# A change to a kernel

A Trainium2 kernel in raw Bass. Each change is traced through the code before it is run; then its result is given, and at the end why.

## The inputs

From the reference program:

~~~python
kernel_name = 'mk_prb_d1_jaxref_r4_e2b38f'
~~~

The reference program's inputs, by name, type and shape:

~~~text
L0_attn_hidden_states: float32 [2, 4096, 512]
L0_attn_Wq: float32 [512, 512]
L0_attn_Wk: float32 [512, 512]
L0_attn_Wv: float32 [512, 512]
L0_attn_Wb: float32 [512, 16]
L0_attn_o_norm_weight: float32 [32]
L0_attn_Wo: float32 [512, 512]
L0_ffn_gate_w: float32 [512, 1536]
L0_ffn_up_w: float32 [512, 1536]
L0_ffn_down_w: float32 [1536, 512]
L0_ffn_gate_scale: float32 [1536]
L0_ffn_up_scale: float32 [1536]
L0_ffn_down_scale: float32 [512]
~~~

## The kernel

This version passes the check below. Parts that the changes do not touch are left out, as marked.

~~~python
import concourse.bass as bass
from concourse import mybir
from contextlib import ExitStack
BATCH, LENGTH, DM = 2, 4096, 512
HEADS, DH = 16, 32
INNER = 1536
P = 128
SPAN_B = 256
SPANS = LENGTH // SPAN_B
TOK = BATCH * SPAN_B
TILES = TOK // P
CHUNK = 32
STEPS = SPAN_B // CHUNK
BC = BATCH * STEPS
QUADS = P // DH
MS = HEADS // QUADS
KT_ = DM // P
IC = INNER // P
LN_EPS = O_EPS = 1e-05
TURNS = SPANS
JOB_K, JOB_B, JOB_Q, JOB_V, JOB_WO, JOB_GU, JOB_DN = (0, 2, 5, 7), 4, (1, 3, 6, 8), (9, 10, 11, 12), (13, 14, 15, 16), 17, 41
PROJECTIONS = 13
XT_BANKS = [0, 2, 3, 0]
NEXT_XT_BANK = 0
DENSE, XT_FIRST = 49, 4
XT_AT = {1: 0, 2: 1, 4: 2, 5: 3}
TILED = 32
DONE_UW, DONE_CHAIN = 8, 16
V_STEPS, P_STEPS = 87, 23
FUSE_RING = 4
V_AT = {0: 0, 2: 1, 7: 2, 12: 3}
P_AT = 4
OUT_AT = {16: 0, 20: 1, 23: 2, 25: 3}
SCALE_AT = 8
FUSE_AT = {29: 0, 33: 1, 36: 2, 39: 3, 42: 4, 46: 5, 49: 6, 54: 7, 59: 8}
LOW_BEFORE, LATE_HALVES = 8, 4
VK_FIRST = 32
VK_AT = {ic: range(VK_FIRST + 4 * ic, VK_FIRST + 4 * ic + 4) for ic in range(8)}
APPLY_AT, APPLY_LATE = {2: 1}, {0: 0}
Q_SUM_AT, Q_SUM_FIRST = {3: 0}, {4: 1, 6: 2, 7: 3}
DOWN_FIRST, DOWN_AT = {3: 0, 5: 1}, {6: 2, 7: 3}
NEWTONS = 3
GU_PIECES, PIECES = 2 * KT_, 2 * KT_ + 4
P_PIECES = 2
NORM_BANK = 3
LEAST, STEP_UP = 1.5 * 2.0 ** 14, 2.0 ** 20
FUSE_FIRST_AT = {22: 0, 26: 1, 30: 2, 34: 3, 38: 4, 43: 5, 48: 6, 53: 7, 59: 8}
DOWN_PIECE_AT = {14: 2, 18: 3}
V_SKIPPED, P_SKIPPED = 3, 11
def gate_up_job(half):
    return JOB_GU + half
def bank_of(job):
    return job % 4 if job < JOB_DN + 3 else JOB_DN % 4
FILL_CHAIN = 6
def fill_at(c, half):
    return (2 * c + half) * FILL_CHAIN
def dense_order():
    order = [("job", n) for n in range(JOB_DN)]
    for c in range(STEPS):
        if c in XT_AT:
            order.append(("xt", XT_AT[c]))
        if c % 2:
            order.append(("job", JOB_DN + c // 2))
    return {name: n for n, name in enumerate(order)}
DONE = dense_order()
def delta_block_kernel(nc: bass.Bass, x: bass.AP, wq: bass.AP, wk: bass.AP, wv: bass.AP, wb: bass.AP,
                       onw: bass.AP, wo: bass.AP, gate_w: bass.AP, up_w: bass.AP, down_w: bass.AP,
                       gate_s: bass.AP, up_s: bass.AP, down_s: bass.AP, out: bass.AP):
    F32, F16, BF16, I32 = mybir.dt.float32, mybir.dt.float16, mybir.dt.bfloat16, mybir.dt.int32
    ALU = mybir.AluOpType
    ACT = mybir.ActivationFunctionType
    AX = mybir.AxisListType.X
# ... lines 73 to 75 left out
    with ctx:
        def sb(name, shape, dt=F32):
            return ctx.enter_context(nc.sbuf_tensor(name, shape, dt))
        def sem(name):
            return ctx.enter_context(nc.semaphore(name))
# ... lines 81 to 88 left out
        xt_lo = sb("xt_lo", [P, KT_, TOK], F16)
        f_hi = sb("f_hi", [P, IC, TOK], F16)
        f_lo = sb("f_lo", [P, IC, TOK], F16)
        sg = sb("sg", [P, 2, TOK])
        fuse = sb("fuse", [P, FUSE_RING, TOK])
        kpv = sb("kpv", [P, 3, MS * BC * DH])
        qt = sb("qt", [P, MS * BC, DH])
        kq = sb("kq", [P, MS * BC, 2, CHUNK])
        at = sb("at", [P, 2048])
        mt = sb("mt", [P, 2048])
        outer_v = sb("outer_v", [P, 512])
        outer_p = sb("outer_p", [P, 256])
        state = sb("state", [P, BATCH, MS, DH])
        bt = sb("bt", [P, BC, CHUNK])
        tb = sb("tb", [P, MS, BC])
        beta = sb("beta", [P, MS * BC])
        ssk, ssq, sso = (sb(n, [P, MS * BC]) for n in ("ssk", "ssq", "sso"))
        rk, ro, newton = (sb(n, [P, MS * BC]) for n in ("rk", "ro", "newton"))
        q_scale = sb("q_scale", [P, 1])
        k_least = sb("k_least", [P, 1])
        beta_t, sig_t, kk_t, rkk_t = (sb(n, [P, 2, CHUNK]) for n in ("beta_t", "sig_t", "kk_t", "rkk_t"))
        stats = sb("stats", [P, TILES, 6])
        mv = sb("mv", [P, TILES, 2])
        var_e = sb("var_e", [P, TILES])
        rstd = sb("rstd", [P, TILES])
# ... lines 114 to 134 left out
        D = [ctx.enter_context(nc.psum_tensor(f"D{b}", [P, 512], F32)) for b in range(4)]
        T_all = ctx.enter_context(nc.psum_tensor("T", [P, 4, 512], F32))
        T = [T_all[:, b, :] for b in range(4)]
# ... lines 138 to 161 left out
        def slot(n):
            if n < GU_PIECES:
                return (n, 1) if n < P_PIECES else (n + 2, 1) if n < P_PIECES + 4 else (n, 2)
            return (0, 2, 1, 3)[n - GU_PIECES], (2, 1, 2, 1)[n - GU_PIECES]
        def magnitude(n):
            if n < P_PIECES:
                return stage[2 + n][:, 0:INNER // 2].bitcast(BF16)
            return in_halves(mt if n < GU_PIECES else flat(fuse), 1024)[n % 2]
        def rounded_home(n):
            if n < GU_PIECES:
                return wgu[:, n // 2, (n % 2) * INNER:(n % 2 + 1) * INNER]
            ic = 3 * (n - GU_PIECES)
            return wd[:, ic:ic + 3, :].rearrange("p c d -> p (c d)")
# ... lines 175 to 197 left out
        u_ready, w_ready, r_ready, s_ready = sem("u_ready"), sem("w_ready"), sem("r_ready"), sem("s_ready")
# ... lines 199 to 204 left out
        def at_span(it, turn, per_span, n=0, turns=TURNS):
            return it * (turns * per_span) + (turn * per_span + n)
        block = ctx.enter_context(nc.Block())
        @block.sync
        def _(sp):
            def load_piece(n):
                w, where = stage[slot(n)[0]], stage_loaded[slot(n)[0]]
                if n < GU_PIECES:
                    sp.dma_start(w, (gate_w, up_w)[n % 2][(n // 2) * P:(n // 2 + 1) * P, :]).then_inc(where, 16)
                else:
                    r = 3 * (n - GU_PIECES) * P
                    sp.dma_start(w.rearrange("p (c d) -> p c d", c=3),
                                 down_w[r:r + 3 * P, :].rearrange("(c p) d -> p c d", p=P)).then_inc(where, 16)
            def load_w(n, dst, src):
                sp.dma_start(dst[:, :, :].rearrange("p n d -> p (n d)").rearrange("p (k c) -> p k c", k=KT_),
                             src.rearrange("(k p) c -> p k c", p=P)).then_inc(w_loaded[n], 16)
# ... lines 221 to 236 left out
            load_piece(P_PIECES + 4)
            sp.dma_start(gs[:, :], gate_s.rearrange("(c p) -> p c", p=P), allow_slow_non_contiguous=True).then_inc(small_loaded, 16)
            sp.dma_start(us[:, :], up_s.rearrange("(c p) -> p c", p=P), allow_slow_non_contiguous=True).then_inc(small_loaded, 16)
            sp.dma_start(ds_row[:, :], down_s.partition_broadcast(P)).then_inc(small_loaded, 16)
            sp.wait_ge(v_rounded, 4)
            load_piece(P_PIECES + 5)
            def load_x(span, par, b):
                sp.dma_start(xs[:, par, 2 * b:2 * b + 2, :], x_v[b, span]).then_inc(x_loaded[b], 16)
            def store_y(span, par, b):
                sp.dma_start(out_v[b, span], xs[:, par, 2 * b:2 * b + 2, :]).then_inc(y_stored, 16)
# ... lines 247 to 249 left out
            with sp.Fori(0, (SPANS - 2) // 2) as it:
                for par in range(2):
                    for b in range(BATCH):
                        sp.wait_ge(wo_added, at_span(it, par, TILES, 2 * b + 2, turns=2))
                        sp.nop(nofuse=True)
                        store_y(it * 2 + par, par, b)
                        sp.wait_ge(y_stored, at_span(it, par, 32, 16 * b + 16, turns=2))
                        sp.nop(nofuse=True)
                        load_x(it * 2 + (par + 2), par, b)
            for b in range(BATCH):
                sp.wait_ge(wo_added, TILES * (SPANS - 2) + 2 * b + 2)
                store_y(SPANS - 2, 0, b)
                sp.wait_ge(y_stored, 32 * (SPANS - 2) + 16 * b + 16)
                load_x(0, 0, b)
            sp.wait_ge(wo_added, TILES * SPANS)
            for b in range(BATCH):
                store_y(SPANS - 1, 1, b)
            sp.wait_ge(y_stored, 32 * SPANS)
            for b in range(BATCH):
                sp.wait_ge(x_loaded[b], 16 * (SPANS + 1))
        @block.tensor
        def _(pe):
            def quads(out, lhs, rhs, start=True, shared=False):
                for h in range(QUADS):
                    s = slice(32 * h, 32 * h + 32)
                    last = nc.tensor.matmul(out[s], lhs[s], rhs[s], start=start, stop=True, skip_group_check=shared)
                return last
            def transpose_xn(j, bank):
                for k in range(KT_):
                    last = nc.tensor.transpose(D[bank][:, k * P:(k + 1) * P], xn[:, j, k * P:(k + 1) * P], ident[:, :])
                last.then_inc(dense_done, 1)
            def project_out(j, bank, first=0, end=12, last=False):
                hi, lo = (last_hi, last_lo) if last else (o_hi, o_lo)
                for n in range(first, end):
                    m = n // 3
                    if last and n % 3 == 0:
                        pe.wait_ge(olo_ready, SPANS + m)
                    o_part, w = ((hi, wo_hi), (lo, wo_hi), (hi, wo_lo))[n % 3]
                    ins = nc.tensor.matmul(D[bank][:, :], o_part[:, m, j * P:(j + 1) * P], w[:, m, :],
                                            start=n == 0, stop=n == 11)
                if end == 12:
                    ins.then_inc(dense_done, 1)
            pe.wait_ge(consts, 2)
            for j in range(TILES):
# ... lines 294 to 298 left out
            def all_spans(it=0):
                for turn in range(TURNS):
                    par = turn % 2
                    opening = turn == 0
                    def since(per_span, n=0):
                        return at_span(it, turn, per_span, n)
                    def take(job):
# ... lines 306 to 325 left out
                        else:
                            half = before - JOB_GU
                            pe.wait_ge(f_ready if half % 2 else sg_ready, since(IC, half // 2 + 1))
                        return bank_of(job)
                    def project(job, first=0, end=12):
                        if opening and not first:
                            pe.wait_ge(proj_ready, 2 if job == JOB_K[0] else 5 if job in JOB_V else 3)
# ... lines 333 to 341 left out
                        if n == len(products) - 1:
                            last.then_inc(dense_done, 1 + TILES if opening and job == JOB_V[MS - 1] else 1)
                    def gate_up(half, first=0, end=KT_):
                        bank = bank_of(gate_up_job(half)) if first else take(gate_up_job(half))
                        ic, side = divmod(half, 2)
                        c = side * INNER + ic * P
                        for k in range(first, end):
                            nc.tensor.matmul(D[bank][:, :], wgu[:, k, c:c + P], xt_hi[:, k, :], start=k == 0, stop=False)
                            last = nc.tensor.matmul(D[bank][:, :], wgu[:, k, c:c + P], xt_lo[:, k, :],
                                                    start=False, stop=k == KT_ - 1)
                        if end == KT_:
                            last.then_inc(dense_done, 1)
                    def gram(g):
                        pe.wait_ge(kwide_ready, since(MS, g // 2 + 1))
# ... lines 356 to 362 left out
                        for n in range(8):
                            both = kq_flat.rearrange("p (n t) -> p n t", t=2 * CHUNK)[:, 8 * g + n, :]
                            last = quads(T[g % 4][:, 64 * n:64 * n + 64], both[:, 0:CHUNK], both)
                        last.then_inc(tiled_done, 1)
                    pe.wait_ge(xt_lo_ready, since(TILES, TILES))
                    for job in range(5):
# ... lines 369 to 377 left out
                    if opening:
                        pe.wait_ge(kwide_ready, MS)
                        for n in range(GU_PIECES):
                            pe.wait_ge(sq_ready, n + 1)
                            for c in range(IC):
                                last = nc.tensor.matmul(D[NORM_BANK][:, 12 * n + c:12 * n + c + 1], squares[n][:, c * P:(c + 1) * P], ones[:, :],
                                                        start=True, stop=True)
                            last.then_inc(norms_full, 1)
                    gram(4)
                    gram(5)
# ... lines 388 to 393 left out
                    if not opening:
                        pe.wait_ge(olo_ready, since(1))
                        for j in range(TILES):
                            project_out(j, take(JOB_WO[j]))
                    for half in range(2 * IC - LATE_HALVES):
                        gate_up(half)
                    def down(j, first, end):
                        bank = bank_of(JOB_DN + j) if first else take(JOB_DN + j)
                        for n in range(first, end):
                            ic = n // 2
                            if j == 0 and (n == first or n % 2 == 0):
                                pe.wait_ge(flo_ready, since(IC, ic + 1))
                            if j == 0 and n == 0:
                                pe.wait_ge(wd_ready, 1)
                            last = nc.tensor.matmul(D[bank][:, :], (f_hi, f_lo)[n % 2][:, ic, j * P:(j + 1) * P], wd[:, ic, :],
                                                    start=n == 0, stop=n == 2 * IC - 1)
                        if end == 2 * IC:
                            last.then_inc(dense_done, 1)
                    def fill(first):
                        down(first // 24, first % 24, first % 24 + FILL_CHAIN)
                    if opening:
                        pe.wait_ge(ffn_ready, 1)
                    pe.wait_ge(kt_ready, since(MS, MS))
                    pe.wait_ge(vk_ready, since(1, 1))
                    for g in range(8):
                        pe.wait_ge(tt_ready, since(2, g // 4 + 1))
                        if g < 4:
                            pe.wait_ge(m_ready, since(2, 2))
                            pe.wait_ge(p_ready, since(2, 2))
                        else:
                            pe.wait_ge(u_ready, since(8, g - 3))
                        pe.nop(nofuse=True)
                        for n in range(8):
                            pc = 8 * g + n
                            last = quads(T[g % 4][:, 64 * n:64 * n + 64], tt[:, pc // 32, :, pc % 32], kpv[:, 1:3, pc * DH:(pc + 1) * DH])
                        last.then_inc(tiled_done, 1)
                        gate_up(2 * IC - LATE_HALVES + g // 2, 2 * (g % 2), 2 * (g % 2) + 2)
                    def transpose_next(j):
                        pe.wait_ge(xn_ready, since(TILES, TILES + j + 1))
                        pe.wait_ge(*((f_ready, since(IC, IC)) if j == 0 else (xt_lo_ready, since(TILES, TILES + j))))
                        transpose_xn(j, NEXT_XT_BANK)
                    for c in range(STEPS):
                        if c == 0:
                            pe.wait_ge(w_ready, since(8, 8))
                        pe.wait_ge(s_ready, since(STEPS, c))
                        pe.wait_ge(*((o_ready, since(STEPS, c - 1)) if c >= 2 else (u_ready, since(8, 8))))
                        pe.nop(nofuse=True)
                        for b in range(BATCH):
                            for m in range(MS):
                                pc = m * BC + b * STEPS + c
                                last = quads(T[2 * (c % 2) + b][:, 96 * m:96 * m + 64], state[:, b, m, :],
                                             kq_flat[:, 64 * pc:64 * pc + 64], start=m == 0, shared=True)
                        last.then_inc(tiled_done, 1)
                        fill(fill_at(c, 0))
                        if c in XT_AT:
                            transpose_next(XT_AT[c])
                        pe.wait_ge(r_ready, since(STEPS, c + 1))
                        pe.nop(nofuse=True)
                        for b in range(BATCH):
                            for m in range(MS):
                                pc = m * BC + b * STEPS + c
                                last = quads(T[2 * (c % 2) + b][:, 96 * m + 32:96 * m + 96], vt[:, pc, :],
                                             kpv[:, 0:2, pc * DH:(pc + 1) * DH], start=False, shared=True)
                        last.then_inc(tiled_done, 1)
                        fill(fill_at(c, 1))
            all_spans()
            pe.wait_ge(dn_ready, TILES * SPANS)
            pe.wait_ge(xt_lo_ready, TILES * (SPANS + 1))
            for j in range(TILES):
                project_out(j, j, last=True)
        @block.scalar
        def _(act):
            def evacuate_xt(j, bank):
                nc.scalar.activation(xt_hi[:, :, j * P:(j + 1) * P], D[bank][:, :].rearrange("p (k n) -> p k n", k=KT_),
                                     ACT.Copy).then_inc(xt_hi_ready, 1)
            act.dma_start(wb_raw[:, :, :], wb.rearrange("(k p) c -> p k c", p=P)).then_inc(w_loaded[3], 16)
            for h in range(QUADS):
                act.dma_start(onw4[32 * h:32 * h + 32, :], onw.rearrange("(d o) -> d o", o=1), allow_slow_non_contiguous=True).then_inc(onw_loaded, 16)
            def magnitude_of(n):
                where, uses = slot(n)
                act.wait_ge(stage_loaded[where], 16 * uses)
                if P_PIECES + 2 <= n < GU_PIECES:
                    act.wait_ge(v_rounded, n - P_PIECES - 1)
                elif GU_PIECES <= n < GU_PIECES + 2:
                    act.wait_ge(v_rounded, 5)
                elif n >= GU_PIECES + 2:
                    act.wait_ge(wd_rounded, n - GU_PIECES - 1)
                nc.scalar.activation(magnitude(n), stage[where], ACT.Abs, scale=STEP_UP).then_inc(magnitude_ready, 1)
# ... lines 482 to 486 left out
            magnitude_of(P_PIECES)
            act.wait_ge(onw_loaded, 16 * QUADS)
            act.wait_ge(w_loaded[4], 16)
            nc.scalar.activation(pt[:, :, :], pt[:, :, :], ACT.Identity, scale=onw4[:, :]).then_inc(onw_done, 1)
# ... lines 491 to 499 left out
            def square_of(n):
                if n < P_PIECES:
                    act.wait_ge(p_rounded, n + 1)
                    act.wait_ge(proj_ready, 3)
                else:
                    act.wait_ge(v_rounded, (n if n < 6 else 7) - P_PIECES + 1)
                    act.wait_ge(proj_ready, 4 if n in (4, 5) else 3)
                nc.scalar.activation(squares[n], rounded_home(n), ACT.Square).then_inc(sq_ready, 1)
            def all_spans(it=0):
                for turn in range(TURNS):
                    par = turn % 2
                    def since(per_span, n=0):
                        return at_span(it, turn, per_span, n)
                    def full(name):
                        act.wait_ge(dense_done, since(DENSE, XT_FIRST + DONE[name] + 1))
# ... lines 515 to 518 left out
                    def evacuate_k(m):
                        full(("job", JOB_K[m]))
                        bank = bank_of(JOB_K[m])
                        nc.scalar.activation(kq[:, m * BC:(m + 1) * BC, 0, :], D[bank][:, :].rearrange("p (n t) -> p n t", t=CHUNK),
                                             ACT.Copy).then_inc(kwide_ready, 1)
                    def evacuate_q(m):
                        full(("job", JOB_Q[m]))
                        bank = bank_of(JOB_Q[m])
                        nc.scalar.activation(kq[:, m * BC:(m + 1) * BC, 1, :], D[bank][:, :].rearrange("p (n t) -> p n t", t=CHUNK),
                                             ACT.Copy).then_inc(qwide_ready, 1)
                    def square_q(m):
                        act.wait_ge(f_ready, since(IC, IC))
                        act.wait_ge(flo_ready, since(IC, IC))
                        nc.scalar.activation(q_sqs[m].rearrange("p (n t) -> p n t", t=CHUNK), kq[:, m * BC:(m + 1) * BC, 1, :],
                                             ACT.Square, scale=w_inv[:, 0:1]).then_inc(q_sq, 1)
                    def beta_tanh():
                        act.wait_ge(b_summed, since(1, 1))
                        nc.scalar.activation(tb[:, :, :], tb[:, :, :], ACT.Tanh, scale=w_inv[:, 3:4]).then_inc(tb_ready, 1)
# ... lines 537 to 573 left out
                    def values_by_k(n):
                        v_problem = vt[:, n, :]
                        return nc.scalar.activation(v_problem, v_problem, ACT.Identity, scale=rk[:, n:n + 1])
                    def high_part(ic):
                        act.wait_ge(f_ready, since(IC, ic + 1))
                        nc.scalar.activation(f_hi[:, ic, :], fuse[:, ic % FUSE_RING, :], ACT.Copy).then_inc(fhi_ready, 1)
                    def silu_gate(ic):
                        full(("job", gate_up_job(2 * ic)))
                        if ic >= 2:
                            act.wait_ge(f_ready, since(IC, ic - 1))
                        nc.scalar.activation(sg[:, ic % 2, :], D[bank_of(gate_up_job(2 * ic))][:, :], ACT.Silu,
                                             scale=gs[:, ic:ic + 1]).then_inc(sg_ready, 1)
                    def copy_u(g):
                        act.wait_ge(w_ready, since(8, g + 1))
                        nc.scalar.activation(vt[:, 8 * g:8 * g + 8, :],
                                             T[g % 4][:, :].rearrange("p (n a d) -> p n a d", n=8, a=2)[:, :, 1, :],
                                             ACT.Copy).then_inc(u_ready, 1)
# ... lines 591 to 595 left out
                    for ic in range(early):
# ... lines 597 to 601 left out
                        if opening and ic >= 4:
# ... lines 603 to 605 left out
                            if row == IC - 1:
                                ins.then_inc(wd_ready, 1)
                    scaled.then_inc(vk_ready, 1)
                    high_part(early - 1)
# ... lines 610 to 628 left out
            act.wait_ge(o_ready, STEPS * SPANS)
            groups = [slice(m * TOK, (m + 1) * TOK) for m in range(MS)]
            for group in groups:
                nc.scalar.activation(mt[:, group], o_wide[:, group], ACT.Square, scale=q_scale[:, :]).then_inc(o_sq, 1)
            for m in range(MS):
                act.wait_ge(on_ready, SPANS + m)
                nc.scalar.activation(last_hi[:, m, :], o_wide[:, groups[m]], ACT.Copy).then_inc(ohi_ready, 1)
        @block.gpsimd
        def _(pool):
            nc.gpsimd.memset(ident[:, :], 0.0).then_inc(consts, 1)
            pool.wait_ge(consts, 1)
            nc.gpsimd.affine_select(out=ident[:, :], in_=ident[:, :], compare_op=ALU.not_equal, fill=1.0, base=0,
                                    pattern=[[-1, P]], channel_multiplier=1).then_inc(consts, 1)
            nc.gpsimd.memset(neg_half[:, :], -0.5)
            nc.gpsimd.memset(pos_half[:, :], 0.5)
            nc.gpsimd.memset(ones[:, :], 1.0)
            nc.gpsimd.memset(causal[:, :], 1.0).then_inc(consts, 1)
            pool.wait_ge(consts, 3)
            for h in range(QUADS):
                c = causal[32 * h:32 * h + 32, :]
                nc.gpsimd.affine_select(out=c, in_=c, compare_op=ALU.is_ge, fill=0.0, base=0,
                                        pattern=[[1, CHUNK]], channel_multiplier=-1).then_inc(consts, 1)
                pool.wait_ge(consts, 4 + h)
            done = [0]
            def one(ins):
                ins.then_inc(set_p, 1)
                done[0] += 1
                pool.wait_ge(set_p, done[0])
            pool.wait_ge(var_ready, 1)
            nc.gpsimd.tensor_tensor(rstd[:, :], var_e[:, :], neg_half[:, 0:TILES], ALU.pow).then_inc(rstd_ready, 1)
            pool.wait_ge(xn_ready, TILES)
            for n in range(P_PIECES):
                w, c = stage[slot(n)[0]], magnitude(n)
                pool.wait_ge(unit_ready, n + 1)
                one(nc.gpsimd.tensor_tensor(w, w, c, ALU.add))
                nc.gpsimd.tensor_tensor(rounded_home(n), w, c, ALU.subtract).then_inc(p_rounded, 1)
            pool.wait_ge(amax_ready, 5)
            nc.gpsimd.partition_all_reduce(amax_all[:, :], amax[:, :], P, bass.bass_isa.ReduceOp.absmax).then_inc(amax_summed, 1)
            def inverse_root(x, y, step, after_last):
                for n in range(NEWTONS):
# ... lines 669 to 680 left out
            def o_norm(it, turn, step, after_last):
                pool.wait_ge(sso_ready, at_span(it, turn, 1))
                inverse_root(sso[:, :], ro[:, :], step, after_last).then_inc(ro_ready, 1)
            def all_spans(it=0):
                for turn in range(TURNS):
                    par = turn % 2
                    def since(per_span, n=0):
                        return at_span(it, turn, per_span, n)
                    opening = turn == 0
                    steps = [0]
                    def step(ins):
                        ins.then_inc(p_step, 1)
                        steps[0] += 1
                    def after_last():
                        pool.wait_ge(p_step, since(P_STEPS, steps[0] - (0 if opening else P_SKIPPED)))
                        pool.nop(nofuse=True)
                    if opening:
                        pool.wait_ge(norms_full, GU_PIECES)
                    else:
                        o_norm(it, turn, step, after_last)
                        pool.wait_ge(olo_ready, since(1))
                    pool.nop(nofuse=True)
                    nc.gpsimd.memset(t_flat, 0.0).then_inc(zero_ready, 1)
                    if opening:
                        pool.wait_ge(bound2_ready, 1)
                        pool.nop(nofuse=True)
                        nc.gpsimd.tensor_tensor(b_b[:, :], b_a[:, :], pos_half[:, :], ALU.pow).then_inc(bound_ready, 1)
                    pool.wait_ge(ssk_ready, since(1, 1))
                    step(inverse_root(ssk[:, :], rk[:, :], step, after_last))
                    after_last()
                    nc.gpsimd.tensor_tensor(rk[:, :], rk[:, :], ssk[:, :], ALU.mult).then_inc(k_norm_ready, 1)
                    assert steps[0] == P_STEPS - (P_SKIPPED if opening else 0), steps
                    for b in range(BATCH):
                        two = slice(2 * b, 2 * b + 2)
                        pool.wait_ge(var_ready, since(BATCH, b + 2))
                        nc.gpsimd.tensor_tensor(rstd[:, two], var_e[:, two], neg_half[:, two], ALU.pow).then_inc(rstd_ready, 1)
                    def add_down(j):
                        pool.wait_ge(dn_ready, since(TILES, j + 1))
                        pool.nop(nofuse=True)
                        nc.gpsimd.tensor_tensor(xs[:, par, j, :], xs[:, par, j, :], fuse[:, j % 2, :], ALU.add).then_inc(acc_ready, 1)
                    for j in range(TILES):
                        add_down(j)
            all_spans()
        @block.vector
        def _(dve):
            def layer_norm_stats(j, par):
                return nc.vector.bn_stats(stats[:, j, :], xs[:, par, j, :])
            def layer_norm_apply(j, par):
                return nc.vector.tensor_scalar(xn[:, j, :], xs[:, par, j, :], mv[:, j, 0:1], rstd[:, j:j + 1],
                                               ALU.subtract, ALU.mult)
            def low_xt(j, bank):
                nc.vector.tensor_tensor(xt_lo[:, :, j * P:(j + 1) * P], D[bank][:, :].rearrange("p (k n) -> p k n", k=KT_),
                                        xt_hi[:, :, j * P:(j + 1) * P], ALU.subtract).then_inc(xt_lo_ready, 1)
            done = [0]
            def one(ins):
                ins.then_inc(set_v, 1)
                done[0] += 1
                dve.wait_ge(set_v, done[0])
            for b in range(BATCH):
                dve.wait_ge(x_loaded[b], 16)
            for j in range(TILES):
                one(layer_norm_stats(j, 0))
            for j in range(TILES):
                one(nc.vector.bn_aggr(mv[:, j, :], stats[:, j, :]))
            nc.vector.tensor_scalar(var_e[:, :], mv[:, :, 1], LN_EPS, None, ALU.add).then_inc(var_ready, 1)
            def rounded(n, done):
                w, c = stage[slot(n)[0]], magnitude(n)
                dve.wait_ge(magnitude_ready, n + 1)
                one(nc.vector.scalar_tensor_tensor(w, c, LEAST, w, ALU.max, ALU.subtract))
                nc.vector.scalar_tensor_tensor(rounded_home(n), c, LEAST, w, ALU.max, ALU.subtract).then_inc(done, 1)
            def unit_of(n):
                dve.wait_ge(magnitude_ready, n + 1)
                nc.vector.tensor_scalar(magnitude(n), magnitude(n), LEAST, None, ALU.max).then_inc(unit_ready, 1)
            def largest(n, src):
                dve.wait_ge(w_loaded[n], 16)
                nc.vector.tensor_reduce(amax[:, n:n + 1], src, AX, ALU.max, apply_absolute_value=True).then_inc(amax_ready, 1)
            one(nc.vector.memset(w_hi[:, :, 3 * DM:], 0.0))
            one(nc.vector.memset(state[:, :, :, :], 0.0))
            nc.vector.memset(ssq[:, :], 1.0).then_inc(ffn_ready, 1)
            unit_of(0)
            dve.wait_ge(rstd_ready, 1)
            for j in range(TILES):
                layer_norm_apply(j, 0).then_inc(xn_ready, 1)
            unit_of(1)
            largest(1, flat(kt))
            largest(0, flat(qt))
            for j in range(TILES):
                dve.wait_ge(xt_hi_ready, j + 1)
                low_xt(j, XT_BANKS[j])
            largest(2, flat(vt))
# ... lines 771 to 789 left out
            for k in range(KT_):
                ins = nc.vector.scalar_tensor_tensor(wb_out[:, k, :, MS:2 * MS], wb_in[:, k], w_scale[:, 3:4],
                                                     wb_out[:, k, :, 0:MS], ALU.mult, ALU.subtract)
            ins.then_inc(proj_ready, 1)
            def low_w(n, src):
                nc.vector.scalar_tensor_tensor(w_lo[:, :, n * DM:(n + 1) * DM],
                                               flat(src).rearrange("p (k c) -> p k c", k=KT_), w_scale[:, n:n + 1],
                                               w_hi[:, :, n * DM:(n + 1) * DM], ALU.mult, ALU.subtract).then_inc(proj_ready, 1)
# ... lines 798 to 809 left out
            def gate_up_bound():
                dve.wait_ge(norms_full, GU_PIECES)
                dve.wait_ge(small_loaded, 48)
                one(nc.vector.tensor_reduce(bound[:, :], D[NORM_BANK][:, 0:2 * IC * KT_].rearrange("p (k c) -> p c k", k=KT_), AX, ALU.add))
                one(nc.vector.tensor_tensor(b_a[:, :], bound[:, 0:IC], bound[:, IC:], ALU.mult))
                for s in (gs, gs, us, us):
                    one(nc.vector.tensor_tensor(b_a[:, :], b_a[:, :], s[:, :], ALU.mult))
                nc.vector.tensor_scalar(b_a[:, :], b_a[:, :], float(DM) ** 2, None, ALU.mult).then_inc(bound2_ready, 1)
            def gate_up_scale():
                dve.wait_ge(bound_ready, 1)
                one(nc.vector.tensor_scalar(b_b[:, :], b_b[:, :], 2.0 ** -60, 2.0 ** 100, ALU.max, ALU.min))
                one(nc.vector.tensor_scalar(b_a[:, :].bitcast(I32), b_b[:, :].bitcast(I32), 0x7F800000, None, ALU.bitwise_and))
                one(nc.vector.tensor_scalar(row_fs[:, :].bitcast(I32), b_a[:, :].bitcast(I32), -1.0, float((254 + 14) << 23), ALU.mult, ALU.add))
                one(nc.vector.tensor_scalar(row_inv[:, :].bitcast(I32), b_a[:, :].bitcast(I32), float(14 << 23), None, ALU.subtract))
                one(nc.vector.tensor_tensor(usf[:, :], us[:, :], row_fs[:, :], ALU.mult))
            def root_guess(x, y):
                return nc.vector.tensor_scalar(y.bitcast(I32), x.bitcast(I32), -0.5, float(0x5F3759DF), ALU.mult, ALU.add)
            def o_sums(it, turn, after, step):
                dve.wait_ge(o_sq, at_span(it, turn, 1))
                after(step(nc.vector.tensor_reduce(sso[:, :], o_sqs, AX, ALU.add, apply_transpose=True)))
                dve.wait_ge(v_step, at_span(it, turn, V_STEPS, -V_SKIPPED))
                after(step(nc.vector.scalar_tensor_tensor(sso[:, :], sso[:, :], 1.0 / DH, ssq[:, :], ALU.mult, ALU.add)))
                root_guess(sso[:, :], ro[:, :]).then_inc(sso_ready, 1)
            def o_scale(it, turn, after, step):
                dve.wait_ge(ro_ready, at_span(it, turn, 1))
                after(step(nc.vector.transpose(o_sqs, per_token(ro))))
                nc.vector.scalar_tensor_tensor(o_normed, o_wide, q_scale[:, :], mt[:, :], ALU.mult, ALU.mult).then_inc(on_ready, 1)
            def all_spans(it=0):
                for turn in range(TURNS):
                    par = turn % 2
                    def since(per_span, n=0):
                        return at_span(it, turn, per_span, n)
                    opening = turn == 0
                    steps = [0]
                    def step(ins):
                        ins.then_inc(v_step, 1)
                        steps[0] += 1
                        return steps[0]
                    def after(n):
                        dve.wait_ge(v_step, since(V_STEPS, n - (0 if opening else V_SKIPPED)))
                    def full(job):
                        dve.wait_ge(dense_done, since(DENSE, XT_FIRST + DONE["job", job] + 1))
                        return bank_of(job)
                    def group(t, m):
                        return flat(t)[:, m * TOK:(m + 1) * TOK]
                    def k_to_tokens(m):
                        dve.wait_ge(kwide_ready, since(MS, m + 1))
                        nc.vector.transpose(kt[:, m * BC:(m + 1) * BC, :], kq[:, m * BC:(m + 1) * BC, 0, :]).then_inc(kt_ready, 1)
                    def v_to_tokens(m):
                        bank = full(JOB_V[m])
                        nc.vector.transpose(group(vt, m), D[bank][:, :]).then_inc(v_raw, 1)
                    def b_to_tokens():
                        bank = full(JOB_B)
                        nc.vector.transpose(bt[:, :, :].rearrange("p c q -> p (c q)"), D[bank][:, :]).then_inc(b_raw, 1)
                        dve.wait_ge(b_raw, since(1, 1))
                        nc.vector.tensor_tensor(tb[:, :, :], bt[:, :, 0:MS].rearrange("p c m -> p m c"),
                                                bt[:, :, MS:2 * MS].rearrange("p c m -> p m c"), ALU.add).then_inc(b_summed, 1)
                    def beta_to_problems():
                        dve.wait_ge(tb_ready, since(1, 1))
                        step(nc.vector.tensor_scalar(beta[:, :], tb[:, :, :].rearrange("p m c -> p (m c)"), 0.5, 0.5, ALU.mult, ALU.add))
                        after(steps[0])
                        sigmoid[0] = step(nc.vector.transpose(sig_t[:, :, :].rearrange("p s t -> p (s t)"), beta[:, :]))
                    def beta_over_k(s):
                        dve.wait_ge(m_ready, since(2, s + 1))
                        after(step(nc.vector.tensor_scalar(kk_t[:, s], m_flat[:, 1024 * s:1024 * (s + 1):CHUNK + 1], k_least[:, :], None, ALU.max)))
                        after(step(nc.vector.reciprocal(rkk_t[:, s], kk_t[:, s])))
                        after(sigmoid[0])
                        nc.vector.tensor_tensor(beta_t[:, s], sig_t[:, s], rkk_t[:, s], ALU.mult).then_inc(beta_ready, 1)
                    def set_diagonal(s):
                        dve.wait_ge(zero_ready, since(1, 1))
                        nc.vector.tensor_tensor(diagonal(s), sig_t[:, s], rkk_t[:, s], ALU.mult).then_inc(diag_ready, 1)
                    def k_to_norm():
                        after(step(nc.vector.transpose(ssk[:, :], kk_t[:, :, :].rearrange("p s t -> p (s t)"))))
                        root_guess(ssk[:, :], rk[:, :]).then_inc(ssk_ready, 1)
                    sigmoid = [0]
                    m_flat = mt[:, :]
                    def q_sum(m):
                        dve.wait_ge(q_sq, since(MS, m + 1))
                        step(nc.vector.tensor_reduce(ssq[:, m * BC:(m + 1) * BC], q_sqs[m].rearrange("p (n t) -> p n t", t=CHUNK), AX, ALU.add,
                                                     apply_transpose=True))
                        if m == MS - 1:
                            after(steps[0])
                            step(nc.vector.tensor_scalar(ssq[:, :], ssq[:, :], 1e-24, O_EPS, ALU.max, ALU.mult))
                    diagonal = lambda s: t_flat[:, 1024 * s:1024 * (s + 1):CHUNK + 1]
                    def read_grams(s):
                        dve.wait_ge(tiled_done, since(TILED, 4 * s + 4))
                        if not opening:
                            dve.wait_ge(on_ready, since(1))
                        nc.vector.transpose(m_prob[:, s], grams[:, :, 0, :].rearrange("p n j -> p j n")).then_inc(m_ready, 1)
                    def mask_products(s):
                        nc.vector.tensor_tensor(pt[:, 32 * s:32 * s + 32, :], grams[:, :, 1, :],
                                                causal[:, :].unsqueeze(1).to_broadcast([P, 32, CHUNK]), ALU.mult).then_inc(p_ready, 1)
                    def times_beta(s):
                        dve.wait_ge(beta_ready, since(2, s + 1))
                        solved[0] = step(nc.vector.tensor_tensor(m_prob[:, s], m_prob[:, s],
                                                                 beta_t[:, s].unsqueeze(1).to_broadcast([P, CHUNK, CHUNK]), ALU.mult))
                    def o_low():
                        dve.wait_ge(ohi_ready, since(1))
                        nc.vector.tensor_tensor(o_lo, o_normed.rearrange("p (m n) -> p m n", m=MS), o_hi, ALU.subtract).then_inc(olo_ready, 1)
# ... lines 909 to 924 left out
                    def prepare_first():
                        rounded(GU_PIECES - 2, v_rounded)
                        b_to_tokens()
                        rounded(GU_PIECES - 1, v_rounded)
                        dve.wait_ge(consts, 3 + QUADS)
                        read_grams(0)
                        mask_products(0)
# ... lines 932 to 947 left out
                    def low_part(ic):
                        dve.wait_ge(fhi_ready, since(IC, ic + 1))
                        nc.vector.tensor_tensor(f_lo[:, ic, :], fuse[:, ic % FUSE_RING, :], f_hi[:, ic, :],
                                                ALU.subtract).then_inc(flo_ready, 1)
                    def fuse_tile(ic):
                        bank = full(gate_up_job(2 * ic + 1))
                        dve.wait_ge(sg_ready, since(IC, ic + 1))
                        if 0 < ic <= LOW_BEFORE:
                            low_part(ic - 1)
                        dve.wait_ge(flo_ready, since(IC, max(0, ic + 1 - FUSE_RING)))
                        nc.vector.scalar_tensor_tensor(fuse[:, ic % FUSE_RING, :], D[bank][:, :], usf[:, ic:ic + 1], sg[:, ic % 2, :],
                                                       ALU.mult, ALU.mult).then_inc(f_ready, 1)
                    def row_products(j):
                        shape = [P, 2, CHUNK - 1 - j, j + 1]
                        after(solved[0])
                        solved[0] = step(nc.vector.tensor_tensor(products(j), m_prob[:, :, j, j + 1:].unsqueeze(3).to_broadcast(shape),
                                                                 t_prob[:, :, j, 0:j + 1].unsqueeze(2).to_broadcast(shape), ALU.mult))
                    def off_rows(j):
                        rest = t_prob[:, :, j + 1:, 0:j + 1]
                        after(solved[0])
                        solved[0] = step(nc.vector.tensor_tensor(rest, rest, products(j), ALU.subtract))
                    def products(j):
                        rows, cols = CHUNK - 1 - j, j + 1
                        return outer_v[:, 0:2 * rows * cols].rearrange("p (g i c) -> p g i c", g=2, c=cols)
                    def t_transposed(s):
                        after(solved[0])
                        nc.vector.transpose(tt[:, s], t_prob[:, s]).then_inc(tt_ready, 1)
                    def read_w(g):
                        dve.wait_ge(tiled_done, since(TILED, DONE_UW + g + 1))
                        nc.vector.transpose(kq[:, 8 * g:8 * g + 8, 0, :],
                                            T[g % 4][:, :].rearrange("p (n a d) -> p n a d", n=8, a=2)[:, :, 0, :]).then_inc(w_ready, 1)
                    def add_out(j):
                        bank = full(JOB_WO[j])
                        y = xs[:, 1 - par, j, :]
                        nc.vector.scalar_tensor_tensor(y, D[bank][:, :], w_inv[:, 4:5], y, ALU.mult, ALU.add).then_inc(wo_added, 1)
                    def read_statistics(b):
                        dve.wait_ge(x_loaded[b], since(16, 32))
                        dve.nop(nofuse=True)
                        for j in (2 * b, 2 * b + 1):
                            measured[0] = step(layer_norm_stats(j, 1 - par))
                    def aggregate(b):
                        after(measured[0])
                        dve.nop(nofuse=True)
                        for j in (2 * b, 2 * b + 1):
                            measured[0] = step(nc.vector.bn_aggr(mv[:, j, :], stats[:, j, :]))
                        after(measured[0])
                        two = slice(2 * b, 2 * b + 2)
                        nc.vector.tensor_scalar(var_e[:, two], mv[:, two, 1], LN_EPS, None, ALU.add).then_inc(var_ready, 1)
                    def apply_norm(b):
                        dve.wait_ge(rstd_ready, since(BATCH, b + 2))
                        dve.wait_ge(tt_ready, since(2, 2))
                        for j in (2 * b, 2 * b + 1):
                            layer_norm_apply(j, 1 - par).then_inc(xn_ready, 1)
# ... lines 1001 to 1037 left out
                    def read_down(j):
                        bank = full(JOB_DN + j)
                        if j == 0:
                            dve.wait_ge(flo_ready, since(IC, IC))
                        dve.wait_ge(acc_ready, since(TILES, max(0, j - 1)))
                        nc.vector.tensor_tensor(fuse[:, j % 2, :], D[bank][:, :], ds_row[:, :], ALU.mult).then_inc(dn_ready, 1)
                    for c in range(STEPS):
                        blocks = lambda tmp: tmp[:, 0:256].rearrange("p (b m t) -> p b m t", b=BATCH, m=MS)
                        dve.wait_ge(tiled_done, since(TILED, DONE_CHAIN + 2 * c + 1))
                        nc.vector.transpose(blocks(outer_v), chain_banks(c)[:, :, :, 0, :]).then_inc(ws_read, 1)
                        if c == 0:
                            dve.wait_ge(u_ready, since(8, 8))
                        dve.wait_ge(ws_read, since(STEPS, c + 1))
                        u = u_v[:, :, c]
                        nc.vector.tensor_tensor(u, u, blocks(outer_v), ALU.subtract).then_inc(r_ready, 1)
                        if c == 0:
                            fuse_tile(11)
                        if c == 1:
                            low_part(11)
                        if c in APPLY_AT:
                            apply_norm(APPLY_AT[c])
                        if c in DOWN_FIRST:
                            read_down(DOWN_FIRST[c])
                        if c in Q_SUM_FIRST:
                            q_sum(Q_SUM_FIRST[c])
                        dve.wait_ge(tiled_done, since(TILED, DONE_CHAIN + 2 * c + 2))
                        nc.vector.transpose(blocks(outer_p), chain_banks(c)[:, :, :, 2, :]).then_inc(ds_read, 1)
                        dve.wait_ge(ds_read, since(STEPS, c + 1))
                        nc.vector.tensor_tensor(state[:, :, :, :], state[:, :, :, :], blocks(outer_p), ALU.add).then_inc(s_ready, 1)
                        if c in XT_AT:
                            dve.wait_ge(xt_hi_ready, since(TILES, TILES + XT_AT[c] + 1))
                            low_xt(XT_AT[c], NEXT_XT_BANK)
                        if c in APPLY_LATE:
                            apply_norm(APPLY_LATE[c])
                        if c in Q_SUM_AT:
                            q_sum(Q_SUM_AT[c])
                        if c in DOWN_AT:
                            read_down(DOWN_AT[c])
                    assert steps[0] == V_STEPS - (V_SKIPPED if opening else 0), steps
            all_spans()
            count = [0]
            def step(ins):
                ins.then_inc(v_step, 1)
                count[0] += 1
                return count[0]
            def after(n):
                dve.wait_ge(v_step, V_STEPS * SPANS - V_SKIPPED + n)
# ... lines 1085 to 1104 left out
            for j in range(TILES):
                dve.wait_ge(dense_done, XT_FIRST + SPANS * DENSE + j + 1)
                y = xs[:, 1, j, :]
                nc.vector.scalar_tensor_tensor(y, D[j][:, :], w_inv[:, 4:5], y, ALU.mult, ALU.add).then_inc(wo_added, 1)
_INS = ['L0_attn_hidden_states', 'L0_attn_Wq', 'L0_attn_Wk', 'L0_attn_Wv', 'L0_attn_Wb', 'L0_attn_o_norm_weight',
        'L0_attn_Wo', 'L0_ffn_gate_w', 'L0_ffn_up_w', 'L0_ffn_down_w', 'L0_ffn_gate_scale', 'L0_ffn_up_scale',
        'L0_ffn_down_scale']
def kernel(**inputs):
# ... lines 1113 to 1118 left out
    for name in _INS:
        a = _np.ascontiguousarray(inputs[name])
        arrays[f"in_{name}_dram"] = a
        args.append(nc.dram_tensor(f"in_{name}_dram", a.shape, _mybir.dt.from_np(a.dtype), kind="ExternalInput").ap())
    out = nc.dram_tensor("out_0_dram", (BATCH, LENGTH, DM), _mybir.dt.float32, kind="ExternalOutput").ap()
# ... lines 1124 to 1127 left out
~~~

## The check

Each version is built for the chip and then run in the instruction-level simulator with its race detector on. The run must end, and the outputs must be finite and agree with the reference within bounds. A version can fail by a data race, a semaphore race, a deadlock, NaN or inf, wrong values, a read of memory that it has not written, or a refusal by the build. The simulator fills memory that was never written with NaN and refuses most reads of bytes that still belong to an earlier tile.

## Change 1, to the kernel above

~~~diff
--- before.py
+++ after.py
@@ -51,9 +51,9 @@
     return JOB_GU + half
 def bank_of(job):
     return job % 4 if job < JOB_DN + 3 else JOB_DN % 4
-FILL_CHAIN = 6
+FILL_CHAIN = (5, 7)
 def fill_at(c, half):
-    return (2 * c + half) * FILL_CHAIN
+    return c * sum(FILL_CHAIN) + half * FILL_CHAIN[0]
 def dense_order():
     order = [("job", n) for n in range(JOB_DN)]
     for c in range(STEPS):
@@ -98,7 +98,8 @@
         mt = sb("mt", [P, 2048])
         outer_v = sb("outer_v", [P, 512])
         outer_p = sb("outer_p", [P, 256])
-        state = sb("state", [P, BATCH, MS, DH])
+        state = sb("state", [P, BATCH, MS, 2, DH])
+        of_pair = sb("of_pair", [P, 2])
         bt = sb("bt", [P, BC, CHUNK])
         tb = sb("tb", [P, MS, BC])
         beta = sb("beta", [P, MS * BC])
@@ -269,6 +270,11 @@
                 sp.wait_ge(x_loaded[b], 16 * (SPANS + 1))
         @block.tensor
         def _(pe):
+            def pairs(out, lhs, rhs, start=True, shared=False):
+                for h in range(2):
+                    s = slice(64 * h, 64 * h + 64)
+                    last = nc.tensor.matmul(out[s], lhs[s], rhs[s], start=start, stop=True, skip_group_check=shared)
+                return last
             def quads(out, lhs, rhs, start=True, shared=False):
                 for h in range(QUADS):
                     s = slice(32 * h, 32 * h + 32)
@@ -409,8 +415,8 @@
                                                     start=n == 0, stop=n == 2 * IC - 1)
                         if end == 2 * IC:
                             last.then_inc(dense_done, 1)
-                    def fill(first):
-                        down(first // 24, first % 24, first % 24 + FILL_CHAIN)
+                    def fill(first, count):
+                        down(first // 24, first % 24, first % 24 + count)
                     if opening:
                         pe.wait_ge(ffn_ready, 1)
                     pe.wait_ge(kt_ready, since(MS, MS))
@@ -441,10 +447,10 @@
                         for b in range(BATCH):
                             for m in range(MS):
                                 pc = m * BC + b * STEPS + c
-                                last = quads(T[2 * (c % 2) + b][:, 96 * m:96 * m + 64], state[:, b, m, :],
+                                last = pairs(T[2 * (c % 2) + b][:, 96 * m:96 * m + 64], state[:, b, m, :, :].rearrange("p e d -> p (e d)"),
                                              kq_flat[:, 64 * pc:64 * pc + 64], start=m == 0, shared=True)
                         last.then_inc(tiled_done, 1)
-                        fill(fill_at(c, 0))
+                        fill(fill_at(c, 0), FILL_CHAIN[0])
                         if c in XT_AT:
                             transpose_next(XT_AT[c])
                         pe.wait_ge(r_ready, since(STEPS, c + 1))
@@ -455,7 +461,7 @@
                                 last = quads(T[2 * (c % 2) + b][:, 96 * m + 32:96 * m + 96], vt[:, pc, :],
                                              kpv[:, 0:2, pc * DH:(pc + 1) * DH], start=False, shared=True)
                         last.then_inc(tiled_done, 1)
-                        fill(fill_at(c, 1))
+                        fill(fill_at(c, 1), FILL_CHAIN[1])
             all_spans()
             pe.wait_ge(dn_ready, TILES * SPANS)
             pe.wait_ge(xt_lo_ready, TILES * (SPANS + 1))
@@ -736,6 +742,9 @@
                 ins.then_inc(set_v, 1)
                 done[0] += 1
                 dve.wait_ge(set_v, done[0])
+            for h in range(QUADS):
+                for e in range(2):
+                    one(nc.vector.memset(of_pair[32 * h:32 * h + 32, e:e + 1], float(h % 2 == e)))
             for b in range(BATCH):
                 dve.wait_ge(x_loaded[b], 16)
             for j in range(TILES):
@@ -755,7 +764,7 @@
                 dve.wait_ge(w_loaded[n], 16)
                 nc.vector.tensor_reduce(amax[:, n:n + 1], src, AX, ALU.max, apply_absolute_value=True).then_inc(amax_ready, 1)
             one(nc.vector.memset(w_hi[:, :, 3 * DM:], 0.0))
-            one(nc.vector.memset(state[:, :, :, :], 0.0))
+            one(nc.vector.memset(state[:, :, :, :, :], 0.0))
             nc.vector.memset(ssq[:, :], 1.0).then_inc(ffn_ready, 1)
             unit_of(0)
             dve.wait_ge(rstd_ready, 1)
@@ -1063,7 +1072,11 @@
                         dve.wait_ge(tiled_done, since(TILED, DONE_CHAIN + 2 * c + 2))
                         nc.vector.transpose(blocks(outer_p), chain_banks(c)[:, :, :, 2, :]).then_inc(ds_read, 1)
                         dve.wait_ge(ds_read, since(STEPS, c + 1))
-                        nc.vector.tensor_tensor(state[:, :, :, :], state[:, :, :, :], blocks(outer_p), ALU.add).then_inc(s_ready, 1)
+                        for e in range(2):
+                            half = state[:, :, :, e, :].rearrange("p b m d -> p (b m) d")
+                            ins = nc.vector.scalar_tensor_tensor(half, outer_p[:, 0:256].rearrange("p (n d) -> p n d", d=DH), of_pair[:, e:e + 1], half,
+                                                                 ALU.mult, ALU.add)
+                        ins.then_inc(s_ready, 1)
                         if c in XT_AT:
                             dve.wait_ge(xt_hi_ready, since(TILES, TILES + XT_AT[c] + 1))
                             low_xt(XT_AT[c], NEXT_XT_BANK)
~~~

### Trace

1. Hunks in order.
   - `FILL_CHAIN = (5, 7)` and `fill_at`: the ranges of down-projection matmuls issued between chain steps.
   - `state` becomes `[P, BATCH, MS, 2, DH]`, and a new `of_pair [P, 2]` appears. Both are SBUF fp32.
   - `pairs`: two matmuls on 64 partitions each, beside `quads`.
   - `fill(first, count)`: takes an explicit count.
   - The chain's first product in banks `T[2 * (c % 2) + b]` uses `pairs` with 64 stationary columns. The two fills get counts 5 and 7.
   - Eight memsets of `of_pair` go through `one`, on `set_v`.
   - The memset of `state` gets five indices.
   - The state update becomes two `scalar_tensor_tensor` instructions, and the second increments `s_ready`.

2. Do the fills still cover each down job exactly once? `fill_at(c, half)` is 12c + 5·half.
   - c=0: 0..4 and 5..11. c=1: 12..16 and 17..23.
   - c=2 starts at 24, so `first // 24` = 1 and `first % 24` = 0.
   - c=4: 48 gives job 2 at 0..4, and 53 gives 5..11.
   - c=7: 84 gives job 3 at 12..16, and 89 gives 17..23.
   
   The total is 96 = 4 × 24, and no range crosses a multiple of 24. `take` is called only at first = 0, on even c in the first fill, as before. `end == 2 * IC` is met only in the second fill of odd c, after any `transpose_next`. That matches `dense_order`, where "xt" precedes the job. The `dense_done` numbers hold.

3. Can an odd start skip a `flo_ready` wait? The condition is `n == first or n % 2 == 0`. Start 5 has ic = 2 and waits for 3, then 6, 8 and 10 wait for 4, 5 and 6. Start 17 has ic = 8 and waits for 9, then 18 waits for 10, up to 22 for 12. Every ic is covered.

4. Could the seven-matmul fill deadlock? The greatest need in job 0 is `flo_ready` 12, at n = 22 in c=1's second fill. `low_part(11)` comes on VectorE after `r_ready` of c=1 and before its wait for `DONE_CHAIN + 2 * c + 2`. TensorE increments that count before the fill. In c=1's first fill the greatest ic is 16 // 2 = 8, needing 9; the old range 12..17 also reached ic 8. c=0's first fill needs ic 2, and its second needs ic 5, as before. No new wait points the other way round. The producers of low parts 8 to 10 are in left-out lines, but their required counts at these positions did not rise.

5. Is the 64-row product the same as the former four? For pair h, `lhs[s]` is `[64, 64]` with columns (e, d), and `rhs[s]` is `[64, 64]`. Output row 32e + d is the sum over 64 partitions of state[p, e, d] times kq. With e = 0 nonzero only in the even quadrant and e = 1 only in the odd, output quadrant 2h gets quadrant 2h's product and 2h+1 gets 2h+1's. Pair 1 starts at partition 64 in SBUF and PSUM, giving row and column positions 64. The columns (e d) are contiguous, 64 elements, so the rearrangement is valid. The other quadrant contributes finite kq values times zero. All of those columns are covered by the waits for `w_ready` 8 and the earlier q evacuation, since `quads` read all 128 partitions of the same columns.

6. Accumulation bits: for m=0, `start` clears the bank on the two quadrants written. The two pairs together clear all four. Writes set columns 96m..96m+63. The later `quads(..., start=False)` writes 96m+32..96m+95, so it adds on 96m+32..63, where bits are set, and overwrites 64..95, where they are clear. For m=3 the last column is 383, below 512. A second clear at m=1..3 does not occur. The result layout read by `chain_banks(c)` is unchanged.

7. Could different row tiles collide in one bank × quadrant? `pairs` puts rows 0–63 in quadrants 0 and 1, and the next `quads` puts row tile 32 in quadrant 1 of the same bank. The Trainium skill's PSUM page warns about two TensorE writes from different row tiles there at the same time. Between them stand five full-height fill matmuls and `pe.wait_ge(r_ready, since(STEPS, c + 1))`. `r_ready` follows VectorE's transpose of that bank, which waits for the pairs' `tiled_done`. That wait orders completion, not just issue. In reverse, the bank's next `pairs` is at c+2, behind `s_ready`, which follows a read gated on the quads' `tiled_done`. Across a turn the same chain and the intervening gram uses apply. Pair 0 and pair 1 write different quadrants.

8. `of_pair`: h=0 gives (1, 0), h=1 gives (0, 1), h=2 gives (1, 0), h=3 gives (0, 1). That matches the parity in step 5. Starts at 0, 32, 64 and 96 cover all 128 partitions, and each column is written before its first use. Every memset passes `one`, which waits for its own completion. The counter `done[0]` shifts by eight together with `set_v`. No printed absolute wait on `set_v` exists.

9. State update operands: `half` is `[P, 8, 32]`. b strides 256 and m strides 64, so (b m) merges to stride 64 with count 8. `outer_p[:, 0:256]` as (n d) has n = b·4 + m, the same order as `blocks(outer_p)`. The operation is (outer_p × mask) + half. Both tensor inputs are SBUF and start in quadrant 0, so the cross-quadrant hang condition is not met, and the pointer scalar is `[P, 1]` fp32. The masked half adds finite times zero and stays 0 from the memset, which covers both e.

10. Ordering around the update:
    - Reads of `outer_p` follow `dve.wait_ge(ds_read, since(STEPS, c + 1))`.
    - The e=0 and e=1 instructions touch disjoint interleaved elements, so neither depends on the other.
    - Only e=1 increments. Does `s_ready` also cover e=0's write? VectorE is described as a strict FIFO whose next operation starts only after the pipe empties, except for instructions not held. Both have one output and identical starts, and e=1 has the same length. The stale-read warning concerns a later instruction's reads; here the reader is TensorE after e=1's completion, a full instruction later.
    - Is the next e=0 read of `state` at c+1 safe? It follows `tiled_done` for c+1, which TensorE reached only after `s_ready` c+1. The overwrite of `outer_p` follows that same count.
    - TensorE's read of `state` in step c is complete before the update, through `tiled_done` 2c+2. `s_ready` still rises once per step.

11. Other readers of `state`: the printed lines show only the memset, the matmul and the update. The left-out lines carry no edit, and an old four-index use there cannot be ruled out, though the update and product account for its role.

12. Space: `state` grows from 1024 to 2048 bytes per partition, and `of_pair` adds 8 plus padding. The total cannot be formed, because the declarations around `xs`, `w_hi` and `stage` are left out. The printed buffers are large, so this remains an open risk.

13. Weighing: no fault followed from the printed lines. The riskiest new access is the 64-row read of both state halves after a single increment. It is closed by `ins.then_inc(s_ready, 1)` on the later of two in-order VectorE instructions, with `pe.wait_ge(s_ready, since(STEPS, c))`. The remaining doubt is SBUF space, then how strictly in-order completion is credited. The forecast is that the version passes.

Verdict before the run: it passes the check (chance of passing: 83 in 100).

### Result

The version passed the check. It also gave the right result on a Trainium2 chip.

## Why change 1 passed

A near version failed with a data race:

~~~text
RaceCondition: Serialization hazard (Pool instruction with Q7 core 2 writing SBUF partitions 32-47 then Pool instruction with Q7 core 0 writing SBUF partitions 32-47): the earlier instruction is Pool instruction #10 and engine Pool is only synchronized with Pool instructions through #5 when the current instruction issues; two Q7 cores both reading, or both writing, the same 16 SBUF partitions at the same time can corrupt data and hang the Pool engine (seen on trn2 hardware). Make the Pool engine wait for the earlier instruction's completion before it issues the current one.
Earlier instruction:
I-28986 :  PL Memset out=[dt.bfloat16@ones_set:[[1, 128], [1, 1]]] mode=Const constant=16256 
[cut]
~~~

From that version to this one:

~~~diff
--- before.py
+++ after.py
@@ -649,7 +649,4 @@
             nc.gpsimd.memset(pos_half[:, :], 0.5)
             nc.gpsimd.memset(ones[:, :], 1.0)
-            for h in range(QUADS):
-                for e in range(2):
-                    nc.gpsimd.memset(of_pair[32 * h:32 * h + 32, e:e + 1], float(h % 2 == e))
             nc.gpsimd.memset(causal[:, :], 1.0).then_inc(consts, 1)
             pool.wait_ge(consts, 3)
@@ -746,4 +743,7 @@
                 done[0] += 1
                 dve.wait_ge(set_v, done[0])
+            for h in range(QUADS):
+                for e in range(2):
+                    one(nc.vector.memset(of_pair[32 * h:32 * h + 32, e:e + 1], float(h % 2 == e)))
             for b in range(BATCH):
                 dve.wait_ge(x_loaded[b], 16)
~~~

The easiest place to break was the fill of `of_pair`. It is written in 32-partition blocks. In a Pool compute instruction the Q7 cores are counted from the operand's start partition (a settled fact). A full-height memset therefore uses core 2 for partitions 32-47, while one starting at 32 uses core 0.

The near version issued `nc.gpsimd.memset(of_pair[32 * h:32 * h + 32, e:e + 1], ...)` right after `nc.gpsimd.memset(ones[:, :], 1.0)` with no wait. The message names that earlier memset (`ones_set`, Pool #10), with Pool synchronized only through #5. The later instruction is cut off; it is likely the h=1, e=0 memset, the first to start at 32. The rule comes from the message: such writers need a wait between them, even for different bytes.

Here `one(nc.vector.memset(of_pair[...]))` puts the fill on VectorE, and `dve.wait_ge(set_v, done[0])` completes each piece before any use as `of_pair[:, e:e + 1]`. The kernel's own block-wise Pool instructions, the `affine_select` calls on `causal`, stand behind `pool.wait_ge(consts, 3)`, then `pool.wait_ge(consts, 4 + h)`.

The mask stays right: values alternate by quadrant, so each 64-row product adds only zeros from its neighbour quadrant.

The trace in hindsight. Step 8 decided the point that the near version shows: it found every `of_pair` memset on VectorE and waited for through `one`. It did not mention the Pool hazard, which the printed change avoids. Steps 5 and 9 close the arithmetic, steps 6 and 7 the shared PSUM banks, steps 2 to 4 the new ranges.



Step 4 rested on left-out lines for low parts 8 to 10, step 11 for other uses of `state`, and step 12 formed no space total. The pass settles all three for the build and the simulator. Step 10 inferred that the single `s_ready` increment also covers the e=0 update; the race detector accepted it, and the chip run gave the right result, though one run does not prove the order.

To carry over. When a small constant is filled in partition blocks on Pool, compare each block's start partition with that of the unwaited Pool instructions before it, since a different start puts another Q7 core on the same 16 partitions even when the bytes differ.
